# Query/key bias folded into the weights, with re-centred layernorm, a later two-part rotation and a shifted key pipeline

A Trainium2 kernel in Tile, reviewed for correctness before it was run.

## The reference

~~~python
import numpy as np
import jax
import jax.numpy as jnp
def _softmax(x, axis=-1):
    return jax.nn.softmax(x, axis=axis)
def _gelu(x):
    return jax.nn.gelu(x, approximate=True)
def _silu(x):
    return jax.nn.silu(x)
def _sigmoid(x):
    return jax.nn.sigmoid(x)
def _layernorm(x, axis=-1, eps=1e-05):
    m = jnp.mean(x, axis=axis, keepdims=True)
    v = jnp.var(x, axis=axis, keepdims=True)
    return (x - m) / jnp.sqrt(v + eps)
def _scatter_add(tgt, idx, src, axis=0):
    return tgt.at[idx].add(src)
def _segment_sum(src, seg, n):
    return jax.ops.segment_sum(src, seg, n)
kernel_name = 'mk_prb_d1_jaxref_r4_4aa810'
def setup_inputs(seed: int=0):
    np.random.seed(seed)
    _w = jnp.asarray
    def _L0_attn_setup():
        import jax, jax.numpy as jnp
        import numpy as np
        B, S, HID = (1, 1024, 512)
        NH, D = (16, 128)
        RATIO, TOPK, WIN = (4, 8, 128)
        ROPE_DIM = D // 2
        EPS = 1e-06
        NEG = -1e+30
        def rmsnorm(x, w):
            return x * jax.lax.rsqrt(jnp.mean(x * x, axis=-1, keepdims=True) + EPS) * w
        def apply_rope(x, pos):
            half = ROPE_DIM // 2
            inv = 1.0 / 10000.0 ** (jnp.arange(half, dtype=x.dtype) * (2.0 / ROPE_DIM))
            ang = pos.astype(x.dtype)[:, None] * inv[None, :]
            cos, sin = (jnp.cos(ang), jnp.sin(ang))
            x1, x2, rest = (x[..., :half], x[..., half:ROPE_DIM], x[..., ROPE_DIM:])
            return jnp.concatenate([x1 * cos - x2 * sin, x1 * sin + x2 * cos, rest], axis=-1)
        key = jax.random.key(seed)
        ks = jax.random.split(key, 16)
        n = jax.random.normal
        s = 0.02
        return {'hidden_states': n(ks[0], (B, S, HID), jnp.float32), 'Wq': n(ks[1], (HID, NH * D)) * s, 'bq': jnp.zeros((NH * D,)), 'Wcmp': n(ks[2], (HID, 1)) * s, 'bcmp': jnp.zeros((1,)), 'Wk': n(ks[3], (HID, D)) * s, 'bk': jnp.zeros((D,)), 'Wv': n(ks[4], (HID, D)) * s, 'bv': jnp.zeros((D,)), 'Wlk': n(ks[5], (HID, NH * D)) * s, 'blk': jnp.zeros((NH * D,)), 'Wlv': n(ks[6], (HID, NH * D)) * s, 'blv': jnp.zeros((NH * D,)), 'qn_w': jnp.ones((D,)), 'kn_w': jnp.ones((D,)), 'Wo': n(ks[7], (NH * D, HID)) * s, 'bo': jnp.zeros((HID,))}
    _L0_attn_in = _L0_attn_setup()
    def _L0_ffn_setup():
        import jax, jax.numpy as jnp
        import numpy as np
        FP8 = jnp.float8_e4m3fn
        key = jax.random.key(seed)
        k1, k2 = jax.random.split(key)
        input1 = jax.random.normal(k1, (2, 1024, 512), dtype=jnp.float32)
        input2 = jax.random.normal(k2, (512, 512), dtype=jnp.float32)
        scale = jnp.array(0.5, dtype=jnp.float32)
        scale1 = jnp.array(0.5, dtype=jnp.float32)
        return {'input1': input1, 'input2': input2, 'scale': scale, 'scale1': scale1}
    _L0_ffn_in = _L0_ffn_setup()
    _d = {'L0_attn_hidden_states': _L0_attn_in['hidden_states'], 'L0_attn_Wq': _L0_attn_in['Wq'], 'L0_attn_bq': _L0_attn_in['bq'], 'L0_attn_Wcmp': _L0_attn_in['Wcmp'], 'L0_attn_bcmp': _L0_attn_in['bcmp'], 'L0_attn_Wk': _L0_attn_in['Wk'], 'L0_attn_bk': _L0_attn_in['bk'], 'L0_attn_Wv': _L0_attn_in['Wv'], 'L0_attn_bv': _L0_attn_in['bv'], 'L0_attn_Wlk': _L0_attn_in['Wlk'], 'L0_attn_blk': _L0_attn_in['blk'], 'L0_attn_Wlv': _L0_attn_in['Wlv'], 'L0_attn_blv': _L0_attn_in['blv'], 'L0_attn_qn_w': _L0_attn_in['qn_w'], 'L0_attn_kn_w': _L0_attn_in['kn_w'], 'L0_attn_Wo': _L0_attn_in['Wo'], 'L0_attn_bo': _L0_attn_in['bo'], 'L0_ffn_input2': _L0_ffn_in['input2'], 'L0_ffn_scale': _L0_ffn_in['scale'], 'L0_ffn_scale1': _L0_ffn_in['scale1']}
    _x0 = _d['L0_attn_hidden_states']
    _d['L0_attn_hidden_states'] = jax.random.normal(jax.random.fold_in(jax.random.key(seed), 1), (4, 1024, 512), dtype=_x0.dtype)
    del _x0
    return _d
def reference(L0_attn_hidden_states, L0_attn_Wq, L0_attn_bq, L0_attn_Wcmp, L0_attn_bcmp, L0_attn_Wk, L0_attn_bk, L0_attn_Wv, L0_attn_bv, L0_attn_Wlk, L0_attn_blk, L0_attn_Wlv, L0_attn_blv, L0_attn_qn_w, L0_attn_kn_w, L0_attn_Wo, L0_attn_bo, L0_ffn_input2, L0_ffn_scale, L0_ffn_scale1):
    def _L0_attn_ref(hidden_states, Wq, bq, Wcmp, bcmp, Wk, bk, Wv, bv, Wlk, blk, Wlv, blv, qn_w, kn_w, Wo, bo):
        import jax, jax.numpy as jnp
        import numpy as np
        B, S, HID = (1, 1024, 512)
        NH, D = (16, 128)
        RATIO, TOPK, WIN = (4, 8, 128)
        ROPE_DIM = D // 2
        EPS = 1e-06
        NEG = -1e+30
        def rmsnorm(x, w):
            return x * jax.lax.rsqrt(jnp.mean(x * x, axis=-1, keepdims=True) + EPS) * w
        def apply_rope(x, pos):
            half = ROPE_DIM // 2
            inv = 1.0 / 10000.0 ** (jnp.arange(half, dtype=x.dtype) * (2.0 / ROPE_DIM))
            ang = pos.astype(x.dtype)[:, None] * inv[None, :]
            cos, sin = (jnp.cos(ang), jnp.sin(ang))
            x1, x2, rest = (x[..., :half], x[..., half:ROPE_DIM], x[..., ROPE_DIM:])
            return jnp.concatenate([x1 * cos - x2 * sin, x1 * sin + x2 * cos, rest], axis=-1)
        Bq, Sq, _ = hidden_states.shape
        C = Sq // RATIO
        scale = 1.0 / jnp.sqrt(jnp.float32(D))
        pos = jnp.arange(Sq)
        q = (hidden_states @ Wq + bq).reshape(Bq, Sq, NH, D).transpose(0, 2, 1, 3)
        q = apply_rope(rmsnorm(q, qn_w), pos)
        w_log = (hidden_states @ Wcmp + bcmp).reshape(Bq, C, RATIO)
        w_cmp = jax.nn.softmax(w_log, axis=-1)
        entries = jnp.einsum('bcr,bcrh->bch', w_cmp, hidden_states.reshape(Bq, C, RATIO, HID))
        block_ends = jnp.arange(1, C + 1) * RATIO - 1
        ck = apply_rope(rmsnorm(entries @ Wk + bk, kn_w), block_ends)
        cv = entries @ Wv + bv
        sc = jnp.einsum('bhsd,bcd->bhsc', q, ck) * scale
        causal = block_ends[None, None, None, :] <= pos[None, None, :, None]
        sc = jnp.where(causal, sc, NEG)
        tv, ti = jax.lax.top_k(sc, TOPK)
        sel = (tv > NEG / 2).astype(sc.dtype)
        m = jnp.max(tv, axis=-1, keepdims=True)
        e = jnp.exp(tv - m) * sel
        pw = e / jnp.maximum(e.sum(axis=-1, keepdims=True), 1e-09)
        v_g = cv[jnp.arange(Bq)[:, None, None, None], ti]
        ctx_sparse = jnp.einsum('bhsk,bhskd->bhsd', pw, v_g)
        lk = apply_rope(rmsnorm((hidden_states @ Wlk + blk).reshape(Bq, Sq, NH, D).transpose(0, 2, 1, 3), kn_w), pos)
        lv = (hidden_states @ Wlv + blv).reshape(Bq, Sq, NH, D).transpose(0, 2, 1, 3)
        nc = Sq // WIN
        qc = q.reshape(Bq, NH, nc, WIN, D)
        def windowize(x):
            prev = jnp.pad(x, ((0, 0), (0, 0), (WIN, 0), (0, 0)))[:, :, :-WIN].reshape(Bq, NH, nc, WIN, D)
            cur = x.reshape(Bq, NH, nc, WIN, D)
            return jnp.concatenate([prev, cur], axis=3)
        kw, vw = (windowize(lk), windowize(lv))
        i = jnp.arange(WIN)[:, None]
        j = jnp.arange(2 * WIN)[None, :]
        rel = i + WIN - j
        band = (rel >= 0) & (rel <= WIN)
        kpos_ok = jnp.arange(nc)[:, None, None] * WIN - WIN + j[None] >= 0
        mask = band[None] & kpos_ok
        sl = jnp.einsum('bhcqd,bhckd->bhcqk', qc, kw) * scale
        sl = jnp.where(mask[None, None], sl, NEG)
        pl = jax.nn.softmax(sl, axis=-1)
        ctx_local = jnp.einsum('bhcqk,bhckd->bhcqd', pl, vw).reshape(Bq, NH, Sq, D)
        merged = (ctx_sparse + ctx_local) * 0.5
        out = merged.transpose(0, 2, 1, 3).reshape(Bq, Sq, NH * D) @ Wo + bo
        return out
    def _L0_ffn_ref(input1, input2, scale, scale1):
        import jax, jax.numpy as jnp
        import numpy as np
        FP8 = jnp.float8_e4m3fn
        q1 = (input1 * scale).astype(FP8)
        q2 = (input2 * scale1).astype(FP8)
        d1 = q1.astype(jnp.float32) * (1.0 / scale)
        d2 = q2.astype(jnp.float32) * (1.0 / scale1)
        return jnp.einsum('bmk,kn->bmn', d1, d2)
    x = L0_attn_hidden_states
    xn = _layernorm(x, axis=-1)
    x = x + _L0_attn_ref(xn, L0_attn_Wq, L0_attn_bq, L0_attn_Wcmp, L0_attn_bcmp, L0_attn_Wk, L0_attn_bk, L0_attn_Wv, L0_attn_bv, L0_attn_Wlk, L0_attn_blk, L0_attn_Wlv, L0_attn_blv, L0_attn_qn_w, L0_attn_kn_w, L0_attn_Wo, L0_attn_bo) + _L0_ffn_ref(xn, L0_ffn_input2, L0_ffn_scale, L0_ffn_scale1)
    return x
_drawn_inputs = setup_inputs
def setup_inputs(seed=0):
    import zlib
    import numpy as np
    out = dict(_drawn_inputs(seed))
    spreads = {'L0_attn_bq': (0.0, 0.8),
     'L0_attn_bk': (0.0, 0.8),
     'L0_attn_bv': (0.0, 0.8),
     'L0_attn_blk': (0.0, 0.8),
     'L0_attn_blv': (0.0, 0.8),
     'L0_attn_qn_w': (1.0, 0.6),
     'L0_attn_kn_w': (1.0, 0.6),
     'L0_attn_bo': (0.0, 0.8)}
    factors = {'L0_attn_Wq': 8.0,
     'L0_attn_Wcmp': 8.0,
     'L0_attn_Wk': 8.0,
     'L0_attn_Wv': 8.0,
     'L0_attn_Wlk': 8.0,
     'L0_attn_Wlv': 8.0,
     'L0_attn_Wo': 8.0}
    for name, (base, spread) in spreads.items():
        noise = np.random.default_rng([zlib.crc32(name.encode()), seed]).standard_normal(out[name].shape)
        drawn = base * np.exp(spread * noise) if base else spread * noise
        out[name] = jnp.asarray(drawn.astype(out[name].dtype))
    for name, factor in factors.items():
        out[name] = (out[name] * factor).astype(out[name].dtype)
    return out
~~~

## The kernel before

This version passed the check below.

~~~python
import math
from contextlib import ExitStack
import numpy as np
import concourse.bass as bass
import concourse.tile as tile
from concourse import mybir
from concourse.bass import ds, ts
from concourse.masks import make_identity
from concourse._compat import with_exitstack
F32 = mybir.dt.float32
BF16 = mybir.dt.bfloat16
U32 = mybir.dt.uint32
AF = mybir.ActivationFunctionType
ALU = mybir.AluOpType
AX = mybir.AxisListType
P = 128
D = 128
RATIO = 4
ROPE = 64
HALF = ROPE // 2
BLK = 32
NB = P // BLK
EPS_LN = 1e-5
EPS_RMS = 1e-6
NEG = -1e30
TAKEN = 3e38
TAKEN_FROM = 1e38
FP8_MIN_NORMAL = 2.0**-6
FP8_OVERFLOW = 1.1 * 2.0**119
@with_exitstack
def kernel_body(
    ctx: ExitStack,
    tc: tile.TileContext,
    hidden: bass.AP,
    Wq: bass.AP,
    bq: bass.AP,
    Wcmp: bass.AP,
    bcmp: bass.AP,
    Wk: bass.AP,
    bk: bass.AP,
    Wv: bass.AP,
    bv: bass.AP,
    Wlk: bass.AP,
    blk: bass.AP,
    Wlv: bass.AP,
    blv: bass.AP,
    qn_w: bass.AP,
    kn_w: bass.AP,
    Wo: bass.AP,
    bo: bass.AP,
    input2: bass.AP,
    scale: bass.AP,
    scale1: bass.AP,
    rope: bass.AP,
    rows: bass.AP,
    out: bass.AP,
):
    nc = tc.nc
    B, S, HID = hidden.shape
    NH = Wq.shape[1] // D
    KK = HID // P
    NCH = S // P
    NU = NH // 2
    NE = P // RATIO
    NT = B * NCH
    NN = NT * NU
    assert S // RATIO <= 2 * P and NU == 8 and HID == 512
    const = ctx.enter_context(tc.tile_pool(name="const", bufs=1))
    work = ctx.enter_context(tc.tile_pool(name="work", bufs=2))
    dram = ctx.enter_context(tc.tile_pool(name="dram", bufs=2, space=bass.MemoryType.DRAM))
    psum = ctx.enter_context(tc.tile_pool(name="psum", bufs=2, space=bass.MemoryType.PSUM))
    def blocks(v):
        return v.rearrange("p (b i) -> p b i", i=BLK)
    def scratch(name, shape=(P, 512), dtype=F32):
        return work.tile(list(shape), dtype, tag="scratch", name=name, bufs=2)
    def pp(name):
        return psum.tile([P, 512], F32, tag="pp", name=name, bufs=2)
    ctx.enter_context(tc.manual_schedule())
    x_tiles, angles = {}, {}
    def load_x(t, purpose):
        b, c = divmod(t, NCH)
        xt = work.tile([P, HID], F32, tag="x", name=f"x_{purpose}_{t}")
        nc.sync.dma_start(xt, hidden[b, ts(c, P), :])
        x_tiles[purpose, t] = xt
    def load_angles(t):
        c = t % NCH
        cs = work.tile([P, ROPE], F32, tag="cs", name=f"cs_{t}")
        nc.sync.dma_start(cs, rope[ts(c, P), :])
        cse = work.tile([NE, ROPE], F32, tag="cse", name=f"cse_{t}")
        nc.sync.dma_start(
            cse, rope.rearrange("(n r) f -> n r f", r=RATIO)[ts(c, NE), RATIO - 1, :]
        )
        angles[t] = (cs, cse)
    wqk_sb = [const.tile([P, KK, 512], F32, name=f"wqk_{u}") for u in range(NU)]
    wlv_sb = [const.tile([P, KK, 256], F32, name=f"wlv_{u}") for u in range(NU)]
    wo_sb = [const.tile([P, 2, HID], F32, name=f"wo_{u}") for u in range(NU)]
    def load_wqk(u, engine):
        for i, w in enumerate((Wq, Wlk)):
            engine.dma_start(
                wqk_sb[u][:, :, ts(i, 256)], w[:, ts(u, 256)].rearrange("(k p) n -> p k n", p=P)
            )
    def load_wlv(u, engine):
        engine.dma_start(wlv_sb[u], Wlv[:, ts(u, 256)].rearrange("(k p) n -> p k n", p=P))
    def load_wo(u, engine):
        engine.dma_start(wo_sb[u], Wo[ts(u, 256), :].rearrange("(h p) n -> p h n", p=P))
    load_x(0, "norm")
    load_wqk(0, nc.sync)
    load_x(1, "norm")
    load_angles(0)
    wkv_sb = const.tile([P, KK, 2 * D + 1], F32, name="wkv_sb")
    nc.sync.dma_start(wkv_sb[:, :, 0:D], Wk.rearrange("(k p) n -> p k n", p=P))
    nc.sync.dma_start(wkv_sb[:, :, D : 2 * D], Wv.rearrange("(k p) n -> p k n", p=P))
    load_wlv(0, nc.sync)
    load_wqk(1, nc.sync)
    load_angles(1)
    load_wlv(1, nc.sync)
    load_wqk(2, nc.sync)
    load_wlv(2, nc.sync)
    with nc.allow_non_contiguous_dma(reason="512 words once"):
        nc.scalar.dma_start(
            wkv_sb[:, :, 2 * D : 2 * D + 1], Wcmp.rearrange("(k p) o -> p k o", p=P)
        )
    bias_f = work.tile([P, 1024], F32, tag="probT", name="bias_f", bufs=1)[0:BLK, 0:512]
    nc.vector.memset(bias_f, 0.0)
    nc.scalar.dma_start(bias_f[0:NU, 0:256], bq.rearrange("(u n) -> u n", u=NU))
    nc.scalar.dma_start(bias_f[0:NU, 256:512], blk.rearrange("(u n) -> u n", u=NU))
    bkv_sb = const.tile([NE, 2 * D], F32, name="bkv_sb")
    nc.scalar.dma_start(bkv_sb[:, 0:D], bk.partition_broadcast(NE))
    nc.scalar.dma_start(bkv_sb[:, D : 2 * D], bv.partition_broadcast(NE))
    norm_w = const.tile([P, 2, D], F32, name="norm_w")
    nc.scalar.dma_start(norm_w[:, 0, :], qn_w.partition_broadcast(P))
    nc.scalar.dma_start(norm_w[:, 1, :], kn_w.partition_broadcast(P))
    blv_n = work.tile([P, 2, P], F32, tag="cT", name="blv_n", bufs=1)[0:NH, 0, :]
    nc.scalar.dma_start(blv_n, blv.rearrange("(h d) -> h d", h=NH))
    bcmp_sb = const.tile([P, 1], F32, name="bcmp_sb")
    nc.scalar.dma_start(bcmp_sb, bcmp.partition_broadcast(P))
    scales = const.tile([P, 2], F32, name="scales")
    nc.scalar.dma_start(scales[:, 0:1], scale.partition_broadcast(P))
    nc.scalar.dma_start(scales[:, 1:2], scale1.partition_broadcast(P))
    nhalf = const.tile([P, 4], F32, name="nhalf")
    nc.vector.memset(nhalf, -0.5)
    logits = const.tile([P, BLK], F32, name="logits")
    nc.vector.memset(logits, 0.0)
    picks = const.tile([P, NE], F32, name="picks")
    ident = const.tile([P, P], F32, name="ident")
    make_identity(nc, ident)
    inv = const.tile([P, 1], F32, name="inv")
    bias_b = const.tile([P, 512], BF16, name="bias_b")
    nc.vector.memset(bias_b, 0.0)
    sel = const.tile([P, NU], BF16, name="sel")
    mask_b = const.tile([P, 2 * P + NE], BF16, name="mask_b")
    bo_sb = const.tile([P, HID], F32, name="bo_sb")
    blvT = const.tile([P, NH], F32, name="blvT")
    def small_constants():
        nc.vector.tensor_scalar(
            norm_w[:, 0, :], norm_w[:, 0, :], 1.0 / math.sqrt(D), None, ALU.mult
        )
        part = work.tile([P, 1024], F32, tag="probB", name="part", bufs=1).bitcast(BF16)
        part = part[0:BLK, 0:512]
        nc.vector.tensor_copy(bias_b[0:BLK, :], bias_f)
        nc.vector.tensor_tensor(bias_f, bias_f, bias_b[0:BLK, :], ALU.subtract)
        nc.vector.tensor_copy(part, bias_f)
        nc.vector.tensor_copy(bias_b[BLK : 2 * BLK, :], part)
        nc.vector.tensor_tensor(bias_f, bias_f, part, ALU.subtract)
        nc.vector.tensor_copy(bias_b[2 * BLK : 3 * BLK, :], bias_f)
        nc.vector.tensor_tensor(
            sel, ident[:, 0:NU], ident[:, BLK : BLK + NU], ALU.add
        )
        nc.vector.tensor_tensor(
            sel, sel, ident[:, 2 * BLK : 2 * BLK + NU], ALU.add
        )
    def pick_tokens():
        nc.gpsimd.memset(picks, 1.0)
        for base, step, mult in ((0, -RATIO, 1), (RATIO - 1, RATIO, -1)):
            nc.gpsimd.affine_select(
                out=picks,
                in_=picks,
                compare_op=ALU.is_ge,
                fill=0.0,
                base=base,
                pattern=[[step, NE]],
                channel_multiplier=mult,
            )
    def masks():
        mask_f = scratch("mask_f")
        nc.gpsimd.memset(mask_f[:, 0 : 2 * P + NE], 0.0)
        for cols, step, base, mult in (
            (ds(0, P), 1, 0, -1),
            (ds(P, P), -1, 0, 1),
            (ds(2 * P, NE), -RATIO, 1 - RATIO, 1),
        ):
            n = NE if step == -RATIO else P
            nc.gpsimd.affine_select(
                out=mask_f[:, cols],
                in_=mask_f[:, cols],
                compare_op=ALU.is_ge,
                fill=NEG,
                base=base,
                pattern=[[step, n]],
                channel_multiplier=mult,
            )
        nc.vector.tensor_copy(mask_b, mask_f[:, 0 : 2 * P + NE])
    def late_constants():
        nc.scalar.dma_start(bo_sb, bo.partition_broadcast(P))
        nc.vector.tensor_tensor(inv, scales[:, 0:1], scales[:, 1:2], ALU.mult)
        nc.vector.reciprocal(inv, inv)
        bp = pp("blvT_ps")
        nc.tensor.transpose(bp[:, 0:NH], blv_n, ident[:NH, :NH])
        nc.scalar.activation(blvT, bp[:, 0:NH], AF.Copy, scale=0.5)
    def quantize(dst, src, scalar, tag, m=None):
        v = scratch(f"qv_{tag}") if tag[0] == "x" else src
        if m is None:
            m = scratch(f"qm_{tag}")
        nc.vector.tensor_scalar(v, src, scalar, None, ALU.mult)
        nc.vector.tensor_scalar(
            m.bitcast(U32), v.bitcast(U32), 0x7F800000, None, ALU.bitwise_and
        )
        nc.vector.tensor_scalar(m, m, FP8_MIN_NORMAL, 1.5 * 2.0**20, ALU.max, ALU.mult)
        nc.gpsimd.tensor_tensor(v, v, m, ALU.add)
        yield
        nc.gpsimd.tensor_tensor(v, v, m, ALU.subtract)
        yield
        nc.gpsimd.tensor_scalar(m, v, FP8_OVERFLOW, 0.0, ALU.mult, ALU.mult)
        yield
        nc.gpsimd.tensor_tensor(dst, v, m, ALU.add)
        yield
    w2_sb = const.tile([P, KK, HID], BF16, name="w2_sb")
    w2_raw = [wo_sb[NU // 2 + k][:, 0, :] for k in range(KK)]
    def round_w2():
        for k in range(KK):
            spare = wo_sb[NU // 2 + k][:, 1, :]
            yield from quantize(w2_sb[:, k, :], w2_raw[k], scales[:, 1:2], f"w2_{k}", spare)
    def rstd_of(ss, n, mul, eps, name):
        r = work.tile([P, 4], F32, tag="rstd", name=name, bufs=4)
        r = r[: ss.shape[0], 0:n]
        nc.gpsimd.tensor_scalar(r, ss, mul, eps, ALU.mult, ALU.add)
        nc.gpsimd.tensor_tensor(r, r, nhalf[: ss.shape[0], 0:n], ALU.pow)
        return r
    def square_sum(acc, src, name):
        junk = work.tile([P, D], BF16, tag="junk", name=f"junk_{name}", bufs=1)
        nc.scalar.activation(junk[: src.shape[0]], src, AF.Square, accum_out=acc)
    def rotate(th, cs, nh, a, name):
        p = th.shape[0]
        a = a.rearrange("p (h t f) -> p h t f", h=nh, t=2)
        bb = work.tile([P, 4, 2, HALF], F32, tag="ropeb", name=f"rb_{name}", bufs=1)
        bb = bb[:p, 0:nh]
        x12 = th[:, :, 0:ROPE].rearrange("p h (t f) -> p h t f", t=2)
        def wide(v):
            return v.unsqueeze(1).unsqueeze(1).to_broadcast([p, nh, 2, HALF])
        nc.gpsimd.tensor_tensor(bb, x12, wide(cs[:, HALF:ROPE]), ALU.mult)
        nc.vector.tensor_tensor(a, x12, wide(cs[:, 0:HALF]), ALU.mult)
        nc.vector.tensor_tensor(x12[:, :, 0, :], a[:, :, 0, :], bb[:, :, 1, :], ALU.subtract)
        nc.vector.tensor_tensor(x12[:, :, 1, :], a[:, :, 1, :], bb[:, :, 0, :], ALU.add)
    entries = {}
    chunks = {}
    def chunk_prep(t):
        b, c = divmod(t, NCH)
        xt = x_tiles.pop(("norm", t))
        if c == 0:
            entries[b] = (
                work.tile([P, 2 * P], F32, tag="ckT", name=f"ckT_{b}"),
                work.tile([P, 2, D], F32, tag="cv", name=f"cv_{b}"),
            )
        ckT, cv = entries[b]
        st = work.tile([P, 8], F32, tag="lnst", name=f"lnst_{t}")
        nc.vector.bn_stats(st[:, 0:6], xt)
        nc.vector.bn_aggr(st[:, 6:8], st[:, 0:6])
        r = rstd_of(st[:, 7:8], 1, 1.0, EPS_LN, f"lnr_{t}")
        yield "A0"
        if c == 0:
            nc.gpsimd.memset(cv, 0.0)
        yield "B0"
        xn = scratch(f"xn_{t}")
        nc.vector.tensor_scalar(xn, xt, st[:, 6:7], r, ALU.subtract, ALU.mult)
        yield "A1"
        yield "B1"
        xp = pp(f"xp_{t}")
        for k in range(KK):
            nc.tensor.transpose(xp[:, ts(k, P)], xn[:, ts(k, P)], ident)
        yield "A2"
        xnT = work.tile([P, KK, P], F32, tag="xnT", name=f"xnT_{t}")
        nc.scalar.copy(xnT.rearrange("p k s -> p (k s)"), xp)
        chunks[t] = xnT
        yield "B2"
        yp = pp(f"yp_{t}")
        for k in range(KK):
            nc.tensor.matmul(
                yp[:, 0 : 2 * D + 1],
                xnT[:, k, :],
                wkv_sb[:, k, :],
                start=(k == 0),
                stop=(k == KK - 1),
            )
        yield "A3"
        y = scratch(f"y_{t}")[:, 0 : 2 * D + 1]
        nc.scalar.copy(y[:, 0 : 2 * D], yp[:, 0 : 2 * D])
        nc.gpsimd.memset(y[:, 2 * D : 2 * D + 1], 1.0)
        nc.vector.tensor_scalar(
            logits[:, 0:1], yp[:, 2 * D : 2 * D + 1], bcmp_sb, None, ALU.add
        )
        row = work.tile([P, 2, BLK], F32, tag="row", name=f"row_{t}", bufs=1)
        red = work.tile([P, BLK // RATIO], F32, tag="red", name=f"red_{t}", bufs=1)
        nc.vector.transpose(row[:, 0, :], logits)
        fours = row[:, 0, :].rearrange("p (n r) -> p n r", r=RATIO)
        nc.vector.tensor_reduce(red, fours, AX.X, ALU.max)
        nc.vector.tensor_tensor(
            fours, fours, red.unsqueeze(2).to_broadcast([P, BLK // RATIO, RATIO]), ALU.subtract
        )
        nc.scalar.activation(row[:, 0, :], row[:, 0, :], AF.Exp)
        yield "B3"
        yield "A4"
        spread_w = work.tile([P, NE], F32, tag="spread", name=f"spread_{t}", bufs=1)
        nc.vector.transpose(row[:, 1, :], row[:, 0, :])
        nc.vector.tensor_scalar(spread_w, picks, row[:, 1, 0:1], None, ALU.mult)
        yield "B4"
        ep = pp(f"ep_{t}")
        nc.tensor.matmul(ep[0:NE, 0 : 2 * D + 1], spread_w, y, start=True, stop=True)
        yield "A5"
        total = work.tile([NE, 1], F32, tag="total", name=f"total_{t}", bufs=1)
        kv = work.tile([NE, 2, D], F32, tag="kv", name=f"kv_{t}", bufs=1)
        nc.vector.reciprocal(total, ep[0:NE, 2 * D : 2 * D + 1])
        nc.vector.scalar_tensor_tensor(
            kv.rearrange("p h d -> p (h d)"),
            ep[0:NE, 0 : 2 * D],
            total,
            bkv_sb,
            ALU.mult,
            ALU.add,
        )
        yield "B5"
        g, o = divmod(c * NE, P)
        nc.scalar.copy(cv[o : o + NE, g, :], kv[:, 1, :])
        ess = work.tile([NE, 1], F32, tag="ess", name=f"ess_{t}", bufs=1)
        square_sum(ess, kv[:, 0, :], f"e{t}")
        er = rstd_of(ess, 1, 1.0 / D, EPS_RMS, f"er_{t}")
        ck = kv[:, 0:1, :]
        yield "A6"
        yield "B6"
        nc.vector.scalar_tensor_tensor(
            ck[:, 0, :], ck[:, 0, :], er, norm_w[0:NE, 1, :], ALU.mult, ALU.mult
        )
        ra = work.tile([NE, ROPE], F32, tag="ra_e", name=f"ra_e{t}", bufs=1)
        rotate(ck, angles[t][1], 1, ra, f"e{t}")
        yield "A7"
        yield "B7"
        cp = pp(f"cp_{t}")
        nc.tensor.transpose(cp[:, 0:NE], ck[:, 0, :], ident[:NE, :NE])
        yield "A8"
        nc.vector.tensor_copy(ckT[:, ts(c, NE)], cp[:, 0:NE])
        yield "B8"
    def chunk_eight(t):
        xt, xnT = x_tiles["sum", t], chunks[t]
        x8 = work.tile([P, KK * P], BF16, tag="x8", name=f"x8_{t}", bufs=1)
        src = xnT.rearrange("p k s -> p (k s)")
        yield from quantize(x8, src, scales[:, 0:1], f"x_{t}")
        fp = pp(f"fp_{t}")
        for k in range(KK):
            nc.tensor.matmul(
                fp, x8[:, ts(k, P)], w2_sb[:, k, :], start=(k == 0), stop=(k == KK - 1)
            )
        yield
        f = scratch(f"f_{t}")
        nc.vector.scalar_tensor_tensor(f, fp, inv, bo_sb, ALU.mult, ALU.add)
        nc.gpsimd.tensor_tensor(xt, xt, f, ALU.add)
    units = {}
    def place(n):
        return divmod(n, NU)
    def queries(n):
        t, u = place(n)
        xnT = chunks[t]
        qp = psum.tile([P, 512], F32, tag="qp", name=f"qp_{n}")
        for k in range(KK):
            nc.tensor.matmul(qp, xnT[:, k, :], wqk_sb[u][:, k, :], start=(k == 0), stop=False)
        nc.tensor.matmul(
            qp, sel[:, u : u + 1].to_broadcast([P, P]), bias_b, start=False, stop=True
        )
        ss = work.tile([P, 4], F32, tag="ss", name=f"ss_{n}")
        units[n] = {"qp": qp, "ss": ss}
    def squares(n, heads):
        w = units[n]
        for i in heads:
            square_sum(w["ss"][:, i : i + 1], w["qp"][:, ts(i, D)], f"{n}_{i}")
    def spread(n):
        w = units[n]
        w["r"] = rstd_of(w["ss"], 4, 1.0 / D, EPS_RMS, f"r_{n}")
    def normalize(n):
        t, u = place(n)
        w = units[n]
        qp, r = w.pop("qp"), w["r"]
        th = work.tile([P, 4, D], F32, tag="th", name=f"th_{n}", bufs=1)
        for i in range(4):
            nc.vector.scalar_tensor_tensor(
                th[:, i, :],
                qp[:, ts(i, D)],
                r[:, i : i + 1],
                norm_w[:, i // 2, :],
                ALU.mult,
                ALU.mult,
            )
        thb = work.tile([P, NB, 2, 2 * BLK], F32, tag="thb", name=f"thb_{n}", bufs=1)
        spare = thb.rearrange("p b t x -> p (b t x)")[:, 0 : 4 * ROPE]
        rotate(th, angles[t][0], 4, spare, f"{n}")
        w["th"], w["thb"] = th, thb
    def by_dma(n):
        return NU <= n < NN - 1
    def turn_keys_here(n):
        w = units[n]
        th = w.pop("th")
        w.pop("thb")
        w["tq"] = tq = pp(f"tq_{n}")
        for i in range(4):
            nc.tensor.transpose(tq[:, ts(i, P)], th[:, i, :], ident)
    def keep_keys(n):
        w = units[n]
        tq = w.pop("tq").rearrange("p (t g a i) -> p t g a i", t=2, g=2, a=NB)
        qT, lkT = key_tiles(n)
        nc.scalar.copy(qT.rearrange("p a (i g) -> p g a i", g=2), tq[:, 0])
        nc.vector.tensor_copy(lkT.rearrange("p a (g i) -> p g a i", g=2), tq[:, 1])
    def key_tiles(n):
        w = units[n]
        qT = work.tile([P, NB, 2 * BLK], F32, tag="qT", name=f"qT_{n}", bufs=3)
        lkT = work.tile([P, NB, 2 * BLK], F32, tag="lkT", name=f"lkT_{n}", bufs=NU + 3)
        w["qT"], w["lkT"] = qT.rearrange("p a (i g) -> p (a i) g", g=2), lkT
        return qT, lkT
    def turn_keys(n):
        w = units[n]
        th = w.pop("th").rearrange("p g (b i) -> p b g i", i=BLK)
        thb = w.pop("thb")
        nc.vector.transpose(
            thb[:, :, 0, :].rearrange("p b (i g) -> p b g i", g=2), th[:, :, 0:2, :]
        )
        nc.vector.transpose(
            thb[:, :, 1, :].rearrange("p b (g i) -> p b g i", g=2), th[:, :, 2:4, :]
        )
        turned = dram.tile([NB, NB, BLK, 4 * BLK], F32, tag="qk", name=f"qk_{n}")
        for a in range(NB):
            nc.sync.dma_start(
                turned[a].rearrange("b j x -> j b x"),
                thb[ds(a * BLK, BLK)].rearrange("p b t x -> p b (t x)"),
            )
        w["turned"] = turned
    def fetch_keys(n):
        w = units[n]
        turned = w.pop("turned").rearrange("a b j (t x) -> t (b j) a x", t=2)
        for tile_, of in zip(key_tiles(n), (0, 1)):
            nc.sync.dma_start(tile_, turned[of])
    def values_of(n):
        t, u = place(n)
        xnT = chunks[t]
        vp = pp(f"vp_{n}")
        for k in range(KK):
            nc.tensor.matmul(
                vp[:, 0:256],
                xnT[:, k, :],
                wlv_sb[u][:, k, :],
                start=(k == 0),
                stop=(k == KK - 1),
            )
        units[n]["vp"] = vp
    def keep_values(n):
        w = units[n]
        lv = work.tile([P, 2, D], F32, tag="lv", name=f"lv_{n}", bufs=NU + 2)
        nc.scalar.copy(lv.rearrange("p h d -> p (h d)"), w.pop("vp")[:, 0:256])
        w["lv"] = lv
    probs = [work.tile([P, 512], F32, name=f"prob_{h}", bufs=1) for h in range(2)]
    def columns(n):
        t, _ = place(n)
        c = t % NCH
        lo = 0 if c else P
        m = (c + 1) * NE
        return c, m, ds(lo, 2 * P - lo), ds(2 * P, m)
    def scores(n, h):
        t, _ = place(n)
        c, m, loc, spa = columns(n)
        w = units[n]
        qT, lkT = w["qT"], w["lkT"]
        ckT, _ = entries[t // NCH]
        if not h:
            w["sc"] = psum.tile([P, 2, 512], F32, tag="sc", name=f"sc_{n}", bufs=1)
        sc = w["sc"][:, h, :]
        q = qT[:, :, h]
        if c:
            nc.tensor.matmul(
                blocks(sc[:, 0:P]),
                q,
                units[n - NU]["lkT"][:, :, ds(h * BLK, BLK)],
                start=True,
                stop=True,
            )
        nc.tensor.matmul(
            blocks(sc[:, P : 2 * P]), q, lkT[:, :, ds(h * BLK, BLK)], start=True, stop=True
        )
        nc.tensor.matmul(sc[:, spa], q, ckT[:, 0:m], start=True, stop=True)
    def weigh(n):
        c, m, loc, spa = columns(n)
        w = units[n]
        sc = w.pop("sc")
        top = work.tile([P, 2, 8], F32, tag="top", name=f"top_{n}")
        neg = work.tile([P, 2, 2], F32, tag="neg", name=f"neg_{n}")
        tot = work.tile([P, 2, 2], F32, tag="tot", name=f"tot_{n}")
        taken = work.tile([P, 2, 2 * P], BF16, tag="taken", name=f"taken_{n}", bufs=1)
        if n % (NU * NCH) == 0:
            for prob in probs:
                nc.gpsimd.memset(prob[:, 2 * P + NE : 4 * P], 0.0)
        for h in range(2):
            nc.vector.tensor_tensor_reduce(
                sc[:, h, loc],
                sc[:, h, loc],
                mask_b[:, loc],
                -1.0,
                TAKEN,
                ALU.add,
                ALU.min,
                neg[:, h, 0:1],
            )
        last = sc[:, :, ds(2 * P + m - NE, NE)]
        nc.vector.tensor_tensor(
            last,
            last,
            mask_b[:, 2 * P : 2 * P + NE].unsqueeze(1).to_broadcast([P, 2, NE]),
            ALU.add,
        )
        for h in range(2):
            nc.vector.max(top[:, h, :], sc[:, h, spa])
        nc.vector.tensor_scalar(neg[:, :, 1], top[:, :, 0], -1.0, 1e29, ALU.mult, ALU.min)
        for h in range(2):
            nc.scalar.activation(
                probs[h][:, loc],
                sc[:, h, loc],
                AF.Exp,
                bias=neg[:, h, 0:1],
                scale=-1.0,
                accum_out=tot[:, h, 0:1],
            )
        for h in range(2):
            nc.scalar.activation(probs[h][:, spa], sc[:, h, spa], AF.Exp, bias=neg[:, h, 1:2])
        for h in range(2):
            nc.vector.match_replace(taken[:, h, 0:m], top[:, h, :], sc[:, h, spa], TAKEN)
        w.update(tot=tot, taken=taken)
    def settle(n):
        c, m, loc, spa = columns(n)
        w = units[n]
        tot, taken = w["tot"], w.pop("taken")
        for h in range(2):
            nc.vector.scalar_tensor_tensor(
                probs[h][:, spa],
                taken[:, h, 0:m],
                TAKEN_FROM,
                probs[h][:, spa],
                ALU.is_ge,
                ALU.mult,
                accum_out=tot[:, h, 1:2],
            )
        nc.vector.tensor_scalar(tot, tot, 1e-9, None, ALU.max)
        nc.vector.reciprocal(tot, tot)
        for h in range(2):
            nc.vector.tensor_scalar(
                probs[h][:, spa], probs[h][:, spa], tot[:, h, 1:2], None, ALU.mult
            )
    def settle_window(n):
        _, _, loc, _ = columns(n)
        tot = units[n].pop("tot")
        for h in range(2):
            nc.scalar.mul(probs[h][:, loc], probs[h][:, loc], tot[:, h, 0:1])
    def parts_of(n):
        c, m, _, _ = columns(n)
        return range(0 if c else 1, 3 if m <= P else 4)
    def of_heads(tile_, n):
        g = 2 * len(parts_of(n))
        return tile_[:, 0 : NB * g * BLK].rearrange("p (b g i) -> p b g i", g=g, i=BLK)
    def turn(n):
        parts = parts_of(n)
        g = len(parts)
        pb = work.tile([P, 1024], F32, tag="probB", name=f"probB_{n}", bufs=1)
        pb = of_heads(pb, n)
        for h in range(2):
            prob = probs[h]
            nc.vector.transpose(
                pb[:, :, ds(h * g, g), :],
                prob[:, parts[0] * P : (parts[-1] + 1) * P].rearrange(
                    "p (g b i) -> p b g i", b=NB, i=BLK
                ),
            )
        turned = dram.tile([P, 1024], F32, tag="pr", name=f"pr_{n}")
        turned = turned[:, 0 : NB * 2 * g * BLK]
        nc.sync.dma_start(turned, pb.rearrange("p b g i -> p (b g i)"))
        units[n]["pr"] = turned
    def turn_here(n):
        w, parts = units[n], parts_of(n)
        g = len(parts)
        w["tp"] = []
        for h in range(2):
            prob = probs[h]
            if h and g == 2:
                tp = tp[:, g * P :]
            else:
                tp = pp(f"tp_{n}_{h}")
            for i in range(g):
                nc.tensor.transpose(tp[:, ts(i, P)], prob[:, ts(parts[i], P)], ident)
            w["tp"].append(tp[:, 0 : g * P])
    def keep_turned(n):
        w, g = units[n], len(parts_of(n))
        probT = work.tile([P, 1024], F32, tag="probT", name=f"probT_{n}", bufs=1)
        probT = of_heads(probT, n)
        for h, tp in enumerate(w.pop("tp")):
            (nc.vector.tensor_copy if h else nc.scalar.copy)(
                probT[:, :, ds(h * g, g), :],
                tp.rearrange("p (g a i) -> p a g i", a=NB, i=BLK),
            )
        w["probT"] = probT
    def fetch(n):
        probT = work.tile([P, 1024], F32, tag="probT", name=f"probT_{n}", bufs=1)
        probT = of_heads(probT, n)
        turned = units[n].pop("pr").rearrange("(a j) (b x) -> b j a x", a=NB, b=NB)
        for b in range(NB):
            nc.sync.dma_start(
                probT[ds(b * BLK, BLK)].rearrange("j a g i -> j a (g i)"), turned[b]
            )
        units[n]["probT"] = probT
    def values(n):
        t, _ = place(n)
        _, cv = entries[t // NCH]
        w, parts = units[n], parts_of(n)
        cp = psum.tile([P, 2, P], F32, tag="ctx", name=f"cp_{n}", bufs=1)
        probT = w.pop("probT")
        for h in range(2):
            for i in parts:
                if i < 2:
                    v = (w if i else units[n - NU])["lv"][:, h, :]
                else:
                    v = cv[:, i - 2, :]
                nc.tensor.matmul(
                    blocks(cp[:, h, :]),
                    v,
                    probT[:, :, h * len(parts) + i - parts[0], :],
                    start=(i == parts[0]),
                    stop=(i == parts[-1]),
                )
        w["cp"] = cp
    def keep_context(n):
        _, u = place(n)
        w = units[n]
        cT = work.tile([P, 2, P], F32, tag="cT", name=f"cT_{n}", bufs=1)
        cp = w.pop("cp")
        for h in range(2):
            nc.scalar.activation(
                cT[:, h, :],
                cp[:, h, :],
                AF.Identity,
                bias=blvT[:, 2 * u + h : 2 * u + h + 1],
                scale=0.5,
            )
        w["cT"] = cT
    outs = {}
    def to_output(n):
        t, u = place(n)
        b, c = divmod(t, NCH)
        if u == 0:
            outs[t] = psum.tile([P, HID], F32, tag="out", name=f"op_{t}", bufs=1)
        op, cT = outs[t], units[n].pop("cT")
        for h in range(2):
            nc.tensor.matmul(
                op,
                cT[:, h, :],
                wo_sb[u][:, h, :],
                start=(u == 0 and h == 0),
                stop=(u == NU - 1 and h == 1),
            )
        if u == NU - 1:
            xt = x_tiles.pop(("sum", t))
            nc.vector.tensor_tensor(xt, xt, op, ALU.add)
            nc.sync.dma_start(out[b, ts(c, P), :], xt)
    running = []
    def steps(n=1):
        for g in running:
            for _ in range(n):
                next(g, None)
    def until(g, step):
        for at in g:
            if at == step:
                break
    def for_unit(n, *todo):
        if 0 <= n < NN:
            for f, *more in todo:
                f(n, *more)
    first, rounding = chunk_prep(0), round_w2()
    until(first, "A1")
    until(first, "B2")
    small_constants()
    pick_tokens()
    masks()
    for s in range(-3, NN + 2):
        t, u = place(s)
        if s == -2 or u == 7 and 0 <= t and t + 2 < NT:
            running = [*running[-2:], chunk_prep(t + 2)]
        if u == 3 and 0 <= t < NT:
            load_x(t, "sum")
        if u == 6 and 0 <= t < NT:
            running = [*running[-2:], chunk_eight(t)]
        if u == 4 and 0 <= t and t + 2 < NT:
            load_x(t + 2, "norm")
        for_unit(s, (scores, 0), (scores, 1))
        for_unit(s - 2, (keep_context,))
        for_unit(s, (weigh,))
        for_unit(s + 3, (queries,))
        if s + 2 < NU:
            for_unit(s + 2, (turn_keys_here,))
        for_unit(s, (settle,))
        if s < 0:
            until(first, ("B3", "B4", "B6")[s + 3])
        steps()
        for_unit(s + 3, (squares, (0, 1, 2, 3)), (spread,))
        if s + 2 < NU:
            for_unit(s + 2, (keep_keys,))
        for_unit(s, (settle_window,))
        for_unit(s - 2, (to_output,))
        steps()
        if by_dma(s):
            turn(s)
        if s == -1:
            until(first, "B7")
        for_unit(s + 1, (values_of,))
        if s == -1:
            until(first, "B8")
        if not by_dma(s):
            for_unit(s, (turn_here,))
        for_unit(s + 3, (normalize,))
        for_unit(s - 1, (values,))
        if by_dma(s):
            fetch(s)
        else:
            for_unit(s, (keep_turned,))
        if s + 3 >= NU:
            for_unit(s + 3, (turn_keys,), (fetch_keys,))
        for_unit(s + 1, (keep_values,))
        if s < NU:
            if s == -1:
                late_constants()
                for k in range(KK):
                    nc.scalar.dma_start(w2_raw[k], input2[ts(k, P), :])
            if 0 <= s < KK:
                for _ in range(4):
                    next(rounding, None)
            if 3 <= s + 6 < NU:
                load_wqk(s + 6, nc.scalar)
            if 3 <= s + 4 < NU:
                load_wlv(s + 4, nc.scalar)
            if 0 <= s + 1 < NU:
                load_wo(s + 1, nc.scalar)
        if u == 6 and 0 <= t and t + 2 < NT:
            load_angles(t + 2)
        units.pop(s - 1 - NU, None)
_INS = [
    "L0_attn_hidden_states", "L0_attn_Wq", "L0_attn_bq", "L0_attn_Wcmp", "L0_attn_bcmp",
    "L0_attn_Wk", "L0_attn_bk", "L0_attn_Wv", "L0_attn_bv", "L0_attn_Wlk", "L0_attn_blk",
    "L0_attn_Wlv", "L0_attn_blv", "L0_attn_qn_w", "L0_attn_kn_w", "L0_attn_Wo", "L0_attn_bo",
    "L0_ffn_input2", "L0_ffn_scale", "L0_ffn_scale1",
]
_OUTS = [((4, 1024, 512), "float32")]
def _constants(seq):
    freq = np.float32(1.0) / np.float32(10000.0) ** (
        np.arange(HALF, dtype=np.float32) * np.float32(2.0 / ROPE)
    )
    ang = np.arange(seq, dtype=np.float32)[:, None] * freq[None, :]
    rope = np.concatenate([np.cos(ang), np.sin(ang)], axis=1).astype(np.float32)
    r = np.arange(P) % 32
    rows = [(r // 3 == s) for s in range(3)] + [(r % 3 == k) for k in range(3)]
    return {"rope": rope, "rows": np.stack(rows, axis=1).astype(np.float32)}
def kernel(**inputs):
    import concourse.bacc as _bacc
    from concourse.bass_utils import run_bass_kernel_spmd as _run
    nc = _bacc.Bacc("TRN2", target_bir_lowering=False, num_devices=1)
    given = {name: np.ascontiguousarray(inputs[name]).reshape(np.shape(inputs[name]) or (1,)) for name in _INS}
    given.update(_constants(given[_INS[0]].shape[1]))
    arrays, args = {}, []
    for name, a in given.items():
        arrays[f"in_{name}_dram"] = a
        args.append(
            nc.dram_tensor(
                f"in_{name}_dram", a.shape, mybir.dt.from_np(a.dtype), kind="ExternalInput"
            ).ap()
        )
    for i, (shape, dtype) in enumerate(_OUTS):
        dt = mybir.dt.from_np(np.dtype(dtype))
        args.append(nc.dram_tensor(f"out_{i}_dram", shape, dt, kind="ExternalOutput").ap())
    with tile.TileContext(nc) as tc:
        kernel_body(tc, *args)
    r = _run(nc, [arrays], core_ids=[0])
    return r.results[0]["out_0_dram"]
~~~

## The change

Layernormed rows sum to zero over the hidden axis, so row 0 of `Wq` and `Wlk` can be subtracted from every row without changing the product. The emptied row 0 then carries the bias against a constant 1 in the activations, which drops the separate bias matmul for every token tile after the first. The centring gets a second pass so that the row sum really is close to zero. `normalize` moves one iteration later and its rotation is split, so that GpSimd's half overlaps other Vector work, and the key transposes move to match.

~~~diff
--- before.py
+++ after.py
@@ -206,8 +206,23 @@
         nc.vector.reciprocal(inv, inv)
         bp = pp("blvT_ps")
         nc.tensor.transpose(bp[:, 0:NH], blv_n, ident[:NH, :NH])
         nc.scalar.activation(blvT, bp[:, 0:NH], AF.Copy, scale=0.5)
+    first_row = {}
+    def load_first_row(u):
+        row = work.tile([P, 1024], F32, tag="probB", name=f"first_row_{u}", bufs=1)[:, 0:512]
+        for i, w in enumerate((Wq, Wlk)):
+            nc.sync.dma_start(row[:, ts(i, 256)], w[0, ts(u, 256)].partition_broadcast(P))
+        first_row[u] = row
+    def fold_first_row(u):
+        w = wqk_sb[u]
+        nc.vector.tensor_tensor(
+            w, w, first_row.pop(u).unsqueeze(1).to_broadcast([P, KK, 512]), ALU.subtract
+        )
+        for i, bias in enumerate((bq, blk)):
+            nc.sync.dma_start(
+                w[0:1, 0, ts(i, 256)], bias[ts(u, 256)].partition_broadcast(1)
+            )
     def quantize(dst, src, scalar, tag, m=None):
         v = scratch(f"qv_{tag}") if tag[0] == "x" else src
         if m is None:
             m = scratch(f"qm_{tag}")
@@ -241,15 +256,15 @@
         nc.scalar.activation(junk[: src.shape[0]], src, AF.Square, accum_out=acc)
     def rotate(th, cs, nh, a, name):
         p = th.shape[0]
         a = a.rearrange("p (h t f) -> p h t f", h=nh, t=2)
-        bb = work.tile([P, 4, 2, HALF], F32, tag="ropeb", name=f"rb_{name}", bufs=1)
-        bb = bb[:p, 0:nh]
+        bb = work.tile([p, nh, 2, HALF], F32, tag=f"ropeb{nh}", name=f"rb_{name}", bufs=1)
         x12 = th[:, :, 0:ROPE].rearrange("p h (t f) -> p h t f", t=2)
         def wide(v):
             return v.unsqueeze(1).unsqueeze(1).to_broadcast([p, nh, 2, HALF])
         nc.gpsimd.tensor_tensor(bb, x12, wide(cs[:, HALF:ROPE]), ALU.mult)
         nc.vector.tensor_tensor(a, x12, wide(cs[:, 0:HALF]), ALU.mult)
+        yield
         nc.vector.tensor_tensor(x12[:, :, 0, :], a[:, :, 0, :], bb[:, :, 1, :], ALU.subtract)
         nc.vector.tensor_tensor(x12[:, :, 1, :], a[:, :, 1, :], bb[:, :, 0, :], ALU.add)
     entries = {}
     chunks = {}
@@ -269,18 +284,27 @@
         yield "A0"
         if c == 0:
             nc.gpsimd.memset(cv, 0.0)
         yield "B0"
+        off = work.tile([P, 2], F32, tag="off", name=f"off_{t}")
+        nc.gpsimd.tensor_scalar(off[:, 0:1], st[:, 6:7], -1.0, None, ALU.mult)
+        nc.scalar.activation(
+            xt, xt, AF.Identity, bias=off[:, 0:1], scale=1.0, accum_out=off[:, 1:2]
+        )
+        nc.gpsimd.tensor_scalar(off[:, 1:2], off[:, 1:2], 1.0 / HID, None, ALU.mult)
+        yield "A1"
         xn = scratch(f"xn_{t}")
-        nc.vector.tensor_scalar(xn, xt, st[:, 6:7], r, ALU.subtract, ALU.mult)
-        yield "A1"
+        nc.vector.tensor_scalar(xn, xt, off[:, 1:2], r, ALU.subtract, ALU.mult)
         yield "B1"
         xp = pp(f"xp_{t}")
         for k in range(KK):
             nc.tensor.transpose(xp[:, ts(k, P)], xn[:, ts(k, P)], ident)
         yield "A2"
-        xnT = work.tile([P, KK, P], F32, tag="xnT", name=f"xnT_{t}")
-        nc.scalar.copy(xnT.rearrange("p k s -> p (k s)"), xp)
+        xnT = work.tile([P, KK + 1, P], F32, tag="xnT", name=f"xnT_{t}")
+        nc.scalar.copy(xnT[:, 0:KK, :].rearrange("p k s -> p (k s)"), xp)
+        if t:
+            nc.scalar.copy(xnT[:, KK, :], xp[:, 0:P])
+            nc.vector.memset(xnT[0:1, KK, :], 1.0)
         chunks[t] = xnT
         yield "B2"
         yp = pp(f"yp_{t}")
         for k in range(KK):
@@ -339,9 +363,10 @@
         nc.vector.scalar_tensor_tensor(
             ck[:, 0, :], ck[:, 0, :], er, norm_w[0:NE, 1, :], ALU.mult, ALU.mult
         )
         ra = work.tile([NE, ROPE], F32, tag="ra_e", name=f"ra_e{t}", bufs=1)
-        rotate(ck, angles[t][1], 1, ra, f"e{t}")
+        for _ in rotate(ck, angles[t][1], 1, ra, f"e{t}"):
+            pass
         yield "A7"
         yield "B7"
         cp = pp(f"cp_{t}")
         nc.tensor.transpose(cp[:, 0:NE], ck[:, 0, :], ident[:NE, :NE])
@@ -350,9 +375,9 @@
         yield "B8"
     def chunk_eight(t):
         xt, xnT = x_tiles["sum", t], chunks[t]
         x8 = work.tile([P, KK * P], BF16, tag="x8", name=f"x8_{t}", bufs=1)
-        src = xnT.rearrange("p k s -> p (k s)")
+        src = xnT[:, 0:KK, :].rearrange("p k s -> p (k s)")
         yield from quantize(x8, src, scales[:, 0:1], f"x_{t}")
         fp = pp(f"fp_{t}")
         for k in range(KK):
             nc.tensor.matmul(
@@ -369,12 +394,19 @@
         t, u = place(n)
         xnT = chunks[t]
         qp = psum.tile([P, 512], F32, tag="qp", name=f"qp_{n}")
         for k in range(KK):
-            nc.tensor.matmul(qp, xnT[:, k, :], wqk_sb[u][:, k, :], start=(k == 0), stop=False)
-        nc.tensor.matmul(
-            qp, sel[:, u : u + 1].to_broadcast([P, P]), bias_b, start=False, stop=True
-        )
+            nc.tensor.matmul(
+                qp,
+                xnT[:, k if k or not t else KK, :],
+                wqk_sb[u][:, k, :],
+                start=(k == 0),
+                stop=(t > 0 and k == KK - 1),
+            )
+        if not t:
+            nc.tensor.matmul(
+                qp, sel[:, u : u + 1].to_broadcast([P, P]), bias_b, start=False, stop=True
+            )
         ss = work.tile([P, 4], F32, tag="ss", name=f"ss_{n}")
         units[n] = {"qp": qp, "ss": ss}
     def squares(n, heads):
         w = units[n]
@@ -383,9 +415,8 @@
     def spread(n):
         w = units[n]
         w["r"] = rstd_of(w["ss"], 4, 1.0 / D, EPS_RMS, f"r_{n}")
     def normalize(n):
-        t, u = place(n)
         w = units[n]
         qp, r = w.pop("qp"), w["r"]
         th = work.tile([P, 4, D], F32, tag="th", name=f"th_{n}", bufs=1)
         for i in range(4):
@@ -398,10 +429,14 @@
                 ALU.mult,
             )
         thb = work.tile([P, NB, 2, 2 * BLK], F32, tag="thb", name=f"thb_{n}", bufs=1)
         spare = thb.rearrange("p b t x -> p (b t x)")[:, 0 : 4 * ROPE]
-        rotate(th, angles[t][0], 4, spare, f"{n}")
+        w["rotation"] = rotate(th, angles[place(n)[0]][0], 4, spare, f"{n}")
+        next(w["rotation"])
         w["th"], w["thb"] = th, thb
+    def end_rotation(n):
+        for _ in units[n].pop("rotation"):
+            pass
     def by_dma(n):
         return NU <= n < NN - 1
     def turn_keys_here(n):
         w = units[n]
@@ -702,38 +737,43 @@
         for_unit(s, (scores, 0), (scores, 1))
         for_unit(s - 2, (keep_context,))
         for_unit(s, (weigh,))
         for_unit(s + 3, (queries,))
-        if s + 2 < NU:
-            for_unit(s + 2, (turn_keys_here,))
+        if s + 1 < NU:
+            for_unit(s + 1, (turn_keys_here,))
         for_unit(s, (settle,))
+        for_unit(s + 2, (normalize,))
         if s < 0:
             until(first, ("B3", "B4", "B6")[s + 3])
         steps()
         for_unit(s + 3, (squares, (0, 1, 2, 3)), (spread,))
-        if s + 2 < NU:
-            for_unit(s + 2, (keep_keys,))
+        if s + 1 < NU:
+            for_unit(s + 1, (keep_keys,))
         for_unit(s, (settle_window,))
         for_unit(s - 2, (to_output,))
         steps()
         if by_dma(s):
             turn(s)
+        for_unit(s + 2, (end_rotation,))
         if s == -1:
             until(first, "B7")
         for_unit(s + 1, (values_of,))
         if s == -1:
             until(first, "B8")
         if not by_dma(s):
             for_unit(s, (turn_here,))
-        for_unit(s + 3, (normalize,))
         for_unit(s - 1, (values,))
         if by_dma(s):
             fetch(s)
         else:
             for_unit(s, (keep_turned,))
-        if s + 3 >= NU:
-            for_unit(s + 3, (turn_keys,), (fetch_keys,))
+        if s + 2 >= NU:
+            for_unit(s + 2, (turn_keys,), (fetch_keys,))
         for_unit(s + 1, (keep_values,))
+        if 0 <= s < NU:
+            fold_first_row(s)
+        if 0 <= s + 1 < NU:
+            load_first_row(s + 1)
         if s < NU:
             if s == -1:
                 late_constants()
                 for k in range(KK):
~~~

## The check

The check is the build for the chip, then a run in the instruction-level simulator with its race detector on. The run must end, and the outputs must be finite and agree with the reference within bounds. The ways it can end:

A. it passes
B. a data race: two accesses to the same memory (SBUF, PSUM or DRAM) that nothing orders, a PSUM bank conflict among them
C. a semaphore race: a wait that different increments can meet, or an increment or clear that is not ordered with a wait and can change what the wait sees
D. deadlock or hang: instructions wait on each other for ever, whether the build finds the cycle, the simulator stops, or the run times out
E. NaN or inf turns up in an output or on the way
F. wrong values: finite, but they differ from the reference by more than the check allows
G. a read of memory that was never written or still holds another tile's data, or an access out of bounds
H. the build refuses the kernel: no space, an operand or instruction that the hardware rules do not allow, or a check of the builder such as low-precision accumulation
I. the chip stops the program with an error

## The review, before the run

**Fold against its readers.** `wqk_sb[u]` is read unfolded by `queries(u)` at s = u-3. `fold_first_row(u)` runs at s = u, and the folded weights are first read by `queries(8+u)` at s = u+5. The last `wqk` load, `load_wqk(7)`, is issued at s = 1. The bias DMA into `w[0:1, 0, ...]` follows the in-place subtraction on the same tile, so Tile orders it.

**Fold algebra.** The layout `(k p) n -> p k n` puts row 0 at partition 0, k = 0. `xnT[0:1, KK, :]` is set to 1.0 after the copy of `xp[:, 0:P]`. The index `k if k or not t else KK` gives plane KK only for k = 0 and t > 0. Tile 0 leaves that plane unwritten and never reads it. `values_of`, `yp` and `chunk_eight` still use planes 0 to KK-1. `stop` falls on the last k, or on the bias matmul for tile 0.

**Numerics.** After the second centring the row sum is rounding only, about 1e-6. Times a weight near 0.16, that is far below q of about 3.6. Rounding in W - W0 adds about 3e-7.

**`probB`, one slot.** `part` is finished before the loop. `first_row_u` is loaded at s = u-1 and consumed at s = u, and `fold_first_row(s)` precedes `load_first_row(s + 1)`. `turn(8)` needs the slot at s = 8, after fold 7.

**`th` and `thb`, one slot each.** `normalize(s+2)` comes after `turn_keys_here(s+1)` in the same iteration, or after the previous iteration's `turn_keys`. At s = 6 the order is `turn_keys_here(7)`, `normalize(8)`, `end_rotation(8)`, `turn_keys(8)`, which is correct.

**Suspended rotation.** A `steps()` call between the halves can run the one-head `rotate`. It now has its own tag, `ropeb1`, so it cannot wait on the open `ropeb4`. Both reads of `cs` precede the yield. `normalize(8t+7)` runs at s = 8t+5, before `load_angles(t+2)` at s = 8t+6.

**`rstd`, four slots.** `r_n` now lives into the next iteration. The start order is lnr_0, r_0, lnr_1, r_1, er_0, r_2, r_3. Each allocation finds the one four earlier already consumed.

**PSUM.** Banks are pp 2, qp 2, sc 2, ctx 1, out 1, total 8. `queries(s+3)` needs qp_{s+1}, which was normalized at s-1. In pp, `tq` overlaps at most one of ep (s = -1 and s = 3), xp (s = 0), yp (s = 1) or cp (s = 6). After that come vp and tp. The count never passes two.

**Keys.** qT and lkT exist by s = n-1 and `scores(n)` runs at s = n. At the end of s, qT_{s+2} needs qT_{s-1} and lkT_{s+2} needs lkT_{s-9}; both were last read at s-1.

**Scratch and x.** The order is qv, qm, f, xn, y, with two slots. `f` and `xn` are allocated after the quantizer's last step. Changing `xt` in place is safe because the residual reloads x under "sum".

**Activation.** `accum_out` on an unwritten column is already done by `square_sum`. Its bias and accumulator are different columns of `off`.

**SBUF space, the place that deserves the least trust.** With 32-byte padding, `const` takes 145,984 bytes per partition. `work` takes 66,336, including xnT 5,120, lkT 11,264, lv 10,240, ropeb 1,024 + 256 and off 64. The total is 212,320, up 1,344 from before. The Trainium skill's SBUF page gives 224 KiB less 16 KiB of descriptor scratch, or 212,992. About 670 bytes remain, enough for a few small built-in constants but little else.

**Operands.** `partition_broadcast` of a whole 1-D input, `unsqueeze(1).to_broadcast` and whole-tile operands all appear already. The subtraction's two SBUF inputs both start at partition 0.

Chances: A 82%, B 3%, C 1%, D 3%, E 1%, F 3%, G 1%, H 5%, I 1%.

Forecast: A.

## The result

The version passed the check.

## An earlier try

An earlier version of this change deadlocked:

~~~text
DeadlockException: Deadlock detected!
Tile tp_5_0_1013 (needed by I-1014, InstMatmult from kernel.py::635) is waiting for a slot of tag 'pp' of pool 'psum' (bufs=2); all of that tag's slots are held by tq_6_960, vp_6_1008.
Tile rb_e1_982 (needed by I-983, InstTensorTensor from kernel.py::265) is waiting for a slot of tag 'ropeb' of pool 'work' (bufs=1); all of that tag's slots are held by rb_7_977.
If the tiles on a line above must be live at the same time, raise bufs= for their tag or give some of them another tag.
  line 827, in kernel: with tile.TileContext(nc) as tc:
~~~

From that version to this one:

~~~diff
--- before.py
+++ after.py
@@ -257,8 +257,7 @@
     def rotate(th, cs, nh, a, name):
         p = th.shape[0]
         a = a.rearrange("p (h t f) -> p h t f", h=nh, t=2)
-        bb = work.tile([P, 4, 2, HALF], F32, tag="ropeb", name=f"rb_{name}", bufs=1)
-        bb = bb[:p, 0:nh]
+        bb = work.tile([p, nh, 2, HALF], F32, tag=f"ropeb{nh}", name=f"rb_{name}", bufs=1)
         x12 = th[:, :, 0:ROPE].rearrange("p h (t f) -> p h t f", t=2)
         def wide(v):
             return v.unsqueeze(1).unsqueeze(1).to_broadcast([p, nh, 2, HALF])
~~~

## Why

**The open rotation.** An earlier try settles this place. `rotate` now yields in the middle. `normalize(s+2)` runs the first half and `end_rotation` the second, and both `steps()` calls lie between them.

`chunk_prep(1)` joins `running` at s = -2 and takes two yields per trip, so it runs from "B6" to "A7" in the first `steps()` of s = 5. That stretch contains its own one-head rotation, and s = 5 is also the trip of `normalize(7)`.

In code order `rb_7` is written first, then `rb_e1`, and only afterwards does `end_rotation(7)` read `rb_7` for the last time. In the earlier try both had the tag `ropeb` with `bufs=1`. `rb_e1` therefore waited for `rb_7`. The Vector instructions that release `rb_7` come after Vector's subtraction for e1, and that subtraction needs `rb_e1`. The report names exactly this pair. The Vector link is read from the code, since the report does not print it.

The `pp` line of that report is a consequence. In code order of the same trip, `tq_6` and `vp_6` are written before `tp_5_0`. The Vector copy in `keep_keys(6)` that frees `tq_6` comes after the blocked rotation. Nothing about `pp` was changed, and the next version built.

With `tag=f"ropeb{nh}"` the two rotations own separate slots. While a rotation is open it holds `th`, `thb` and `ropeb4`, and no step of `chunk_prep` or `chunk_eight` asks for any of these. Chunk 0 was never exposed: its rotation runs in `until(first, "B7")`, after `end_rotation(1)`.

**A function turned into a generator.** A plain call to `rotate` would now emit nothing. `chunk_prep` drains it with `for _ in rotate(ck, angles[t][1], 1, ra, f"e{t}"):`. Left as a call, the compressed keys would have stayed unrotated and the values would be wrong (not run).

**The later `normalize`.** `queries(s+3)` needs the slot of `qp_{s+1}`, which `normalize` finished with in trip s-1. Both `qp` slots are now needed, and one would not do (not run). `th_{s+2}` follows `turn_keys_here(s+1)` in the same trip, or `turn_keys(s+1)` in the trip before. The last `cs` read of a token tile, in `normalize(8t+7)`, is at s = 8t+5; `load_angles(t+2)` comes at s = 8t+6.

**The fold.** Subtracting row 0 changes the product by row 0 times the sum of xn, and the second centring makes that sum small. Row 0 of the folded weights is then zero, so feature 0 is free to become a 1 that picks up the bias.

The extra plane is needed here, because `yp`, `values_of` and `chunk_eight` need feature 0 unchanged and read planes 0 to KK-1. Writing the 1.0 into plane 0 would have spoiled all three (not run). Weights u are folded at s = u. That is after `queries(u)` at s = u-3 and before `queries(8+u)` at s = u+5. Tile 0 reads them unfolded and keeps its bias matmul.

**What is not settled.** The pass shows that the error stays in bounds, not how large it is. No run of the fold omits the second centring, so its necessity is open. SBUF was large enough; the review's figure of about 670 spare bytes is a count and no tool output shows it.

## On a chip

The kernel contains hard choices, namely the top-8 selection and the FP8 rounding, where a last-bit difference in the re-centred rows or folded products can flip an outcome; this rests on the code. The Trainium skill's page on ScalarE activation LUTs measures `exp` off by up to 165 ULP on silicon. Nothing shown says how the simulator's fp32 matmul rounding and tables compare with a chip on these inputs.

## The review in hindsight

The forecast was right. The deciding step was the "Suspended rotation" paragraph: "It now has its own tag, `ropeb1`, so it cannot wait on the open `ropeb4`." The earlier try shows that this is exactly what separates a deadlock from a pass.

The review says only that `steps()` "can run the one-head `rotate`". Counting the yields would have shown that it really does so, first at s = 5 with unit 7 and then for every later chunk. A second slot, which the new tag gives, is therefore a necessity.

The least trust went to SBUF space. The build shows that the kernel fits and leaves the exact remainder unconfirmed. The `pp`, `rstd` and `qp` counts agree with the code, and no real flaw was found.

## What to carry to other kernels

When a helper is split so that other work runs between its halves, list every tile it holds across the gap and check whether that work asks for the same tag, through the same helper too. With one slot, the second user waits for a release that the code places after it. In a deadlock report with several lines, put waiters and holders in code order first: here one changed tag removed both lines.
